# A change to a kernel

A Trainium2 kernel in raw Bass. Each change is traced through the code before it is run; then its result is given, and at the end why.

## The inputs

From the reference program:

~~~python
kernel_name = 'mk_decoder_postln_d2_seqx_r4_55ddc0'
~~~

The reference program's inputs, by name, type and shape:

~~~text
x: float32 [2, 1024, 256]
ctx_1024: float32 [2, 64, 256]
fside_BxSxS2_0: float32 [2, 1024, 64]
L0_attn_w_in: float32 [768, 256]
L0_attn_b_in: float32 [768]
L0_attn_conv_w: float32 [768, 3]
L0_attn_conv_b: float32 [768]
L0_attn_w1: float32 [64, 33]
L0_attn_b1: float32 [64]
L0_attn_w2: float32 [512, 64]
L0_attn_b2: float32 [512]
L0_attn_filt_bias: float32 [2, 256]
L0_attn_filt_decay: float32 [2, 256]
L0_attn_w_out: float32 [256, 256]
L0_attn_b_out: float32 [256]
L0_xattn_Wq: float32 [256, 256]
L0_xattn_bq: float32 [256]
L0_xattn_Wk: float32 [256, 256]
L0_xattn_bk: float32 [256]
L0_ffn_slot_init: float32 [64, 256]
L0_ffn_w1: float32 [512, 128]
L0_ffn_b1: float32 [128]
L0_ffn_w2: float32 [128, 64]
L0_ffn_b2: float32 [64]
L0_ffn_tau: float32 [1]
L0_ffn_Wih: float32 [768, 256]
L0_ffn_Whh: float32 [768, 256]
L0_ffn_bih: float32 [768]
L0_ffn_bhh: float32 [768]
L0_ffn_wq: float32 [256, 64]
L0_ffn_bq: float32 [64]
L0_ffn_wk: float32 [256, 64]
L0_ffn_bk: float32 [64]
L0_ffn_wv: float32 [256, 256]
L0_ffn_bv: float32 [256]
L0_ffn_ln_g: float32 [256]
L0_ffn_ln_b: float32 [256]
L0_ffn_wvp: float32 [256, 256]
L0_ffn_bvp: float32 [256]
L0_ffn_wo: float32 [256, 256]
L0_ffn_bo: float32 [256]
L1_attn_in_proj_w: float32 [768, 256]
L1_attn_in_proj_b: float32 [768]
L1_attn_out_proj_w: float32 [256, 256]
L1_attn_out_proj_b: float32 [256]
L1_xattn_Wq: float32 [256, 256]
L1_xattn_bq: float32 [256]
L1_xattn_Wk: float32 [256, 256]
L1_xattn_bk: float32 [256]
L1_xattn_Wv: float32 [256, 256]
L1_xattn_bv: float32 [256]
L1_xattn_beta_risk: float32 []
L1_xattn_beta_prio: float32 []
L1_xattn_beta_impl: float32 []
L1_ffn_gate_weight: float32 [32, 256]
L1_ffn_e_score_correction_bias: float32 [32]
L1_ffn_experts_gate_up: float32 [32, 256, 256]
L1_ffn_experts_down: float32 [32, 256, 128]
L1_ffn_shared_gate_w: float32 [256, 256]
L1_ffn_shared_up_w: float32 [256, 256]
L1_ffn_shared_down_w: float32 [256, 256]
~~~

## The kernel

This version passes the check below. Parts that the changes do not touch are left out, as marked.

~~~python
from contextlib import ExitStack
import math
import numpy as np
import concourse.bass as bass
from concourse import mybir
F32 = mybir.dt.float32
F32R = mybir.dt.float32r
ALU = mybir.AluOpType
ACT = mybir.ActivationFunctionType
AX = mybir.AxisListType
B, L, D = 2, 1024, 256
TOK = B * L
P = 128
TILES = TOK // P
UNITS = TILES // 2
GROUPS = TILES // 4
KD = D // P
BANK = 512
BLOCKS = L // P
# ... lines 20 to 38 left out
class Steps:
    def __init__(self, eng, sem):
        self.eng, self.sem, self.n = eng, sem, 0
    def mark(self, ins):
        ins.then_inc(self.sem, 1)
        self.n += 1
        return self.n
    def wait(self, value=None):
# ... lines 47 to 57 left out
def weights(nc, m, scope, tag, parts, flat=None):
    at = 0
# ... lines 60 to 84 left out
def cross_weights(nc, d, m, scope, layer):
# ... lines 86 to 94 left out
    sb = lambda n, shape: scope.enter_context(nc.sbuf_tensor(f"x{layer}_{n}", shape, F32))
# ... lines 96 to 99 left out
    w.widened, w.keys, w.keyed, w.folded, w.ready = (new_semaphore(nc, m, f"x{layer}_{n}") for n in (
        "widened", "keys", "keyed", "folded", "ready"))
def widen_bq(pool, m):
    for e in range(KD):
        pool.tensor_scalar(m.w_cross.bq[:, e, :], m.ones[:, :], col(m, f"x{m.w_cross.layer}_bq", e), 0.0,
                           ALU.mult, ALU.add).then_inc(m.w_cross.widened, 1)
# ... lines 106 to 114 left out
def copy_keys(a, m, bank):
    w, BK = m.w_cross, B * KEYS
    a.wait_ge(w.keys, 1)
    for e in range(KD):
        a.activation(w.KT[:, e, :], m.PS[:, bank, e * BK:(e + 1) * BK], ACT.Identity,
                     bias=col(m, f"x{w.layer}_bk", e)).then_inc(w.keyed, 1)
# ... lines 121 to 130 left out
        ins = t.matmul(m.PS[:, bank, KD * BK:(KD + 1) * BK], w.bq[:, e, :], w.KT[:, e, :], start=e == 0, stop=e == KD - 1)
    ins.then_inc(w.folded, 1)
def copy_folded(a, m, bank):
    w, BK = m.w_cross, B * KEYS
    a.wait_ge(w.folded, 1)
    a.activation(w.A[:, :, :], m.PS[:, bank, 0:(KD + 1) * BK].rearrange("p (k n) -> p k n", k=KD + 1),
                 ACT.Identity).then_inc(w.ready, 1)
def slot_weights(nc, d, m, scope):
    R = B * SLOTS
# ... lines 140 to 151 left out
def axis_weights(nc, d, m):
    fw, iv = (x[:, :, :, :].rearrange("p c z n -> p (c z n)") for x in (m.FW, m.IV))
    m.w_axis = weights(nc, m, None, "aa", (("w", [P, KD, 3 * D], chunks(d["a_inT"])),
                                           ("bias", [P, 3 * D], rows_of(d["a_in_b"]))), flat=fw)
    m.w_axis_out = weights(nc, m, None, "ao", (("w", [P, KD, D], chunks(d["a_outT"])),
                                               ("bias", [P, D], rows_of(d["a_out_b"]))), flat=iv)
def col(m, name, j=0, rows=P):
    at = COLS[name][0] + j
    return m.cols[0:rows, at:at + 1]
# ... lines 161 to 164 left out
def norm_state(nc, m, scope, tag):
    s = Record()
    s.st = scope.enter_context(nc.sbuf_tensor(f"{tag}_st", [P, 2, 2, 6], F32))
    s.mv = scope.enter_context(nc.sbuf_tensor(f"{tag}_mv", [P, UNITS, 2, 2], F32))
# ... lines 169 to 187 stand in the diff
def norm_root(a, m, s, u):
    a.wait_ge(s.stats, 2 * u + 2)
    a.activation(s.std[:, u, :], s.mv[:, u, :, 1], ACT.Sqrt, bias=m.eps[:, 0:1]).then_inc(s.root, 1)
def norm_scale(v, dve, s, u):
    v.wait_ge(s.root, u + 1)
# ... lines 193 to 206 stand in the diff
    for k in range(KD):
        for i in range(2):
            ins = t.transpose(out[:, k, i, :], m.X[:, 2 * u + i, k * P:(k + 1) * P], m.ident[:, :])
    ins.then_inc(s.turned, 1)
def norm_copy(a, m, s, u, banks):
    a.wait_ge(s.turned, u + 1)
    a.activation(m.XT[:, :, 2 * u * P:(2 * u + 2) * P],
                 m.PS[:, banks[u % 2], :].rearrange("p (k t) -> p k t", k=KD), ACT.Identity).then_inc(s.xt_done, 1)
def hyena_prepare(nc, d, m):
# ... lines 216 to 222 left out
    with ExitStack() as scope:
        sem = lambda n: new_semaphore(nc, m, f"pj_{n}")
        sb = lambda n, shape: scope.enter_context(nc.sbuf_tensor(f"pj_{n}", shape, F32))
        W, padded, taps = sb("w", [P, KD, 3 * D]), sb("padded", [P, 2, B, L + 2]), sb("taps", [P, 2, B, L])
        pe, w1, w2 = sb("pe", [EMB, L]), sb("w1", [EMB, 64]), sb("w2", [65, 2 * D])
        negt, rate, shift = sb("negt", [P, BLOCKS]), sb("rate", [P, 2 * D]), sb("shift", [P, 2 * D])
# ... lines 229 to 231 left out
        product, biased, centre, tapped, turned, placed = (sem(n) for n in (
# ... lines 233 to 237 left out
        with nc.Block(no_gpsimd_drain=True) as block:
            @block.sync
            def _(sp):
# ... lines 241 to 243 left out
                sp.dma_start(W[:, :, :], chunks(d["hy_w_inT"])).then_inc(loaded, 16)
                sp.dma_start(m.XT[:, :, 0:BANK], xT[:, :, 0:BANK]).then_inc(xt_loaded[0], 16)
# ... lines 246 to 252 left out
                sp.dma_start(shift[:, :], rows_of(d["hy_fbias"])).then_inc(out_loaded, 16)
                sp.dma_start(m.ident[:, :], d["ident"]).then_inc(loaded, 16)
# ... lines 255 to 263 left out
            def _(t):
                def project(c):
                    for g in range(GROUPS):
# ... lines 267 to 269 left out
                        if n >= 4:
                            t.wait_ge(biased, n - 3)
# ... lines 272 to 275 left out
                def turn(c):
                    t.wait_ge(tapped, 2 * c + 2)
                    for j in range(4):
# ... lines 279 to 283 left out
                        for i in range(4):
                            at = (4 * (j % 2) + i) * P
# ... lines 286 to 307 left out
            def _(a):
# ... lines 309 to 313 left out
                def bias(c):
                    for g in range(GROUPS):
# ... lines 316 to 318 left out
                        at = 1 + BANK * (g % 2)
# ... lines 320 to 328 left out
                for c in range(C):
# ... lines 330 to 335 left out
                    a.activation(taps[:, c % 2, :, :], padded[:, c % 2, :, 1:L + 1], ACT.Identity,
                                 bias=col(m, "conv_b", c), scale=col(m, "conv_w", 3 * c + 1)).then_inc(centre, 1)
            @block.vector
            def _(v):
# ... lines 340 to 348 left out
                def place(c):
                    for j in range(4):
                        v.wait_ge(turned, 4 * c + j + 1)
                        at = (j // 2) * D + (c % 2) * P
# ... lines 353 to 366 left out
                for a in range(BLOCKS):
                    v.wait_ge(drawn, a + 1)
                    v.wait_ge(decayed, a + 1)
                    v.tensor_tensor(H[:, a, :], m.PS[:, 4 + a % 4, :], decay[:, a % 4, :], ALU.mult).then_inc(filtered, 1)
# ... lines 371 to 379 left out
def hyena_convolve(nc, d, m):
    PAIRS = CLASSES // 2
# ... lines 382 to 393 left out
    with ExitStack() as scope:
        sem = lambda n: new_semaphore(nc, m, f"cv_{n}")
        sb = lambda n, shape: scope.enter_context(nc.sbuf_tensor(f"cv_{n}", shape, F32))
# ... lines 397 to 407 left out
        evens_scaled, odds_scaled, mixed, evened, odd_summed, folded, halves = (sem(n) for n in (
            "evens_scaled", "odds_scaled", "mixed", "evened", "odd_summed", "folded", "halves"))
# ... lines 410 to 414 left out
        with nc.Block(no_gpsimd_drain=True) as block:
# ... lines 416 to 419 left out
            def _(t):
                def complex_product(bank, M, c, re, im, sign):
                    plus, minus = (1, 2) if sign > 0 else (2, 1)
                    t.matmul(m.PS[:, bank, :], M[:, c, 0, :], re, start=True, stop=False)
                    t.matmul(m.PS[:, bank, :], M[:, c, minus, :], im, start=False, stop=True)
# ... lines 425 to 432 stand in the diff
                            t.wait_ge(products, 8 * (n - PAIRS) - 4 + 4 * i)
                        complex_product(2 * i, FW, c, U(n)[:, i, 0, :], U(n)[:, i, 1, :], -1).then_inc(spectra, 1)
                def inverse(r):
                    for i, c in enumerate(classes(r)):
# ... lines 437 to 450 left out
            def _(a):
                def scale_evens(tr):
# ... lines 453 to 455 left out
                    for dst, block_, factor in ((W4, 4, math.sqrt(0.5)), (S1, 6, sin(2, 0)), (C1, 6, cos(2, 0))):
                        if tr >= 2:
                            a.wait_ge(updated, remade(tr - 1, block_))
                        a.activation(dst, v(block_), ACT.Copy, scale=factor).then_inc(evens_scaled, 1)
                def scale_odds(k):
# ... lines 461 to 466 left out
                    for dst, block_, factor in ((OD[0], 1, cos(1, j)), (OD[1], 3, cos(3, j)),
                                                (OD[2], 1, -sin(1, j)), (OD[3], 3, -sin(3, j))):
                        a.activation(dst, v(block_), ACT.Copy, scale=factor).then_inc(odds_scaled, 1)
                def keep(n):
                    for i, c in enumerate(classes(n)):
                        a.wait_ge(spectra, 2 * n + i + 1)
                        for r in range(2):
                            a.activation(HS[:, c, r, :], m.PS[:, 2 * i + r, :], ACT.Identity).then_inc(kept, 1)
                def hold(r):
                    for i in range(2):
# ... lines 477 to 479 left out
                        for z in range(2):
                            a.activation(Z[:, i, z, :], m.PS[:, 4 + 2 * i + z, :], ACT.Identity).then_inc(held, 1)
# ... lines 482 to 551 left out
            def _(v):
# ... lines 553 to 616 left out
                def gather(k):
# ... lines 618 to 623 left out
                    for a, g, factor in firsts:
                        if new:
                            v.tensor_scalar(Y[:, a, :], G[g], factor, None, ALU.mult).then_inc(added, 1)
                        else:
                            v.scalar_tensor_tensor(Y[:, a, :], G[g], factor, Y[:, a, :], ALU.mult, ALU.add).then_inc(added, 1)
                    for n, (a, g, factor) in enumerate(seconds):
                        v.wait_ge(added, 15 * k + n + 1)
                        v.scalar_tensor_tensor(Y[:, a, :], G[g], factor, Y[:, a, :], ALU.mult, ALU.add).then_inc(added, 1)
# ... lines 632 to 635 left out
                def update(o):
                    v.wait_ge(added, 30 * (o + 1))
                    for a in UPDATES:
                        v.tensor_tensor(m.V[:, 2, a, :], Y[:, a, :], m.V[:, o, a, :], ALU.mult).then_inc(updated, 1)
# ... lines 640 to 644 left out
                for o in range(ORDERS):
                    at = PAIRS * (o + 1)
# ... lines 647 to 660 left out
def hyena_out(nc, d, m):
    banks = (4, 5)
    with ExitStack() as scope:
        sem = lambda n: new_semaphore(nc, m, f"ho_{n}")
        W, bias = buffers(m.w_hyena_out, "w bias")
        loaded, count = m.w_hyena_out.loaded, m.w_hyena_out.count
        s = norm_state(nc, m, scope, "ho")
        step, biased, vturned, vcopied = (sem(n) for n in ("step", "biased", "vturned", "vcopied"))
        xl = [sem(f"x{u}") for u in range(4)]
        x = d["x"].rearrange("(i p) d -> p i d", p=P)
        with nc.Block(no_gpsimd_drain=True) as block:
            @block.sync
            def _(sp):
                for g in range(4):
                    sp.dma_start(m.X[:, 4 * g:4 * g + 4, :], x[:, 4 * g:4 * g + 4, :]).then_inc(xl[g], 16)
                load(sp, m.w_cross)
            @block.gpsimd
            def _(pool):
                pool.wait_ge(loaded, count)
                for u in range(UNITS):
                    pool.wait_ge(xl[u // 2], 16)
                    xu = m.X[:, 2 * u:2 * u + 2, :]
                    pool.tensor_tensor(xu, xu, bias[:, :].unsqueeze(1).to_broadcast([P, 2, D]), ALU.add).then_inc(biased, 1)
                widen_bq(pool, m)
            @block.tensor
            def _(t):
                def turn(u):
# ... lines 688 to 690 left out
                    for k in range(KD):
                        for i in range(2):
                            at = b * D + k * P
                            ins = t.transpose(m.PS[:, 6 + u % 2, (2 * k + i) * P:(2 * k + i + 1) * P],
                                              m.V[:, 2, a + i, at:at + P], m.ident[:, :])
                    ins.then_inc(vturned, 1)
# ... lines 697 to 708 stand in the diff
                    if u < UNITS:
                        turn(u)
                    if 1 <= u <= UNITS:
                        project(u - 1)
# ... lines 713 to 719 stand in the diff
            @block.scalar
            def _(a):
                for u in range(UNITS + 3):
                    if u < UNITS:
                        a.wait_ge(vturned, u + 1)
                        a.activation(m.XT[:, :, 2 * u * P:(2 * u + 2) * P],
                                     m.PS[:, 6 + u % 2, :].rearrange("p (k t) -> p k t", k=KD),
                                     ACT.Identity).then_inc(vcopied, 1)
# ... lines 728 to 734 stand in the diff
                        copy_keys(a, m, 0)
                    if u == UNITS + 1:
                        copy_folded(a, m, 1)
            @block.vector
            def _(v):
# ... lines 740 to 749 stand in the diff
    turn_banks = (6, 7)
    with ExitStack() as scope:
        sem = lambda n: new_semaphore(nc, m, f"{tag}_{n}")
        sb = lambda n, shape: scope.enter_context(nc.sbuf_tensor(f"{tag}_{n}", shape, F32))
        ctxT, A = m.w_cross.by_name["ctxT"], m.w_cross.A
        loaded, count = m.w_cross.loaded, m.w_cross.count
        S, mx, den = sb("s", [P, GROUPS, 4, KEYS]), sb("mx", [P, GROUPS, 4]), sb("den", [P, GROUPS, 4])
        W, WT = sb("w", [P, TILES, BK]), sb("wT", [P, 2, BANK])
# ... lines 758 to 760 left out
        if layer:
            VAL = sb("val", [P, D])
            WvT, bv, beta, table = buffers(m.w_cross, "wvT bv beta table")
            biased, valued, betas, tabled = sem("biased"), sem("valued"), sem("betas"), sem("tabled")
        else:
            VAL, = buffers(m.w_cross, "val")
        with nc.Block(no_gpsimd_drain=True) as block:
# ... lines 768 to 777 left out
            def _(pool):
                if not layer:
                    pool.memset(W[:, :, :], 0.0).then_inc(zeroed, 1)
                else:
# ... lines 782 to 786 left out
                    pool.tensor_scalar(table[:, :, :], table[:, :, :], beta[:, 0:1], 0.0, ALU.mult, ALU.add).then_inc(tabled, 1)
                    pool.memset(W[:, :, :], 0.0).then_inc(zeroed, 1)
# ... lines 789 to 793 left out
            def _(t):
# ... lines 795 to 799 left out
                def scores(g):
# ... lines 801 to 803 left out
                    for i in range(4):
                        out = m.PS[:, g % 2, i * KEYS:(i + 1) * KEYS]
                        at = (4 * g + i) * P
                        for k in range(KD):
                            ins = t.matmul(out, m.XT[:, k, at:at + P], A[:, k, b * KEYS:(b + 1) * KEYS],
                                           start=k == 0, stop=k == KD - 1)
                    ins.then_inc(scored, 1)
                def attend(g):
                    t.wait_ge(weighted, g + 1)
                    if g >= 1:
                        t.wait_ge(wcopied, g)
                    for i in range(4):
                        ins = t.transpose(m.PS[:, 2, i * P:(i + 1) * P], W[:, 4 * g + i, :], m.ident[:, :])
                    ins.then_inc(wturned, 1)
# ... lines 818 to 828 stand in the diff
                    scores(g)
                if layer:
                    t.wait_ge(biased, 1)
                else:
                    t.wait_ge(loaded, count)
                for g in range(GROUPS + 2):
# ... lines 835 to 839 left out
                    if layer and g >= 2:
                        t.wait_ge(m.gate_loaded, 16)
                        t.wait_ge(shifted, GROUPS)
                        t.wait_ge(s.xt_done, 2 * g - 2)
                        gate_logits(t, m, g - 2, 0)
            @block.scalar
            def _(a):
# ... lines 847 to 852 left out
                for g in range(GROUPS + 2):
                    if g < GROUPS:
                        a.wait_ge(wturned, g + 1)
                        a.activation(WT[:, g % 2, :], m.PS[:, 2, :], ACT.Identity).then_inc(wcopied, 1)
                    if g >= 2:
                        for u in (2 * g - 4, 2 * g - 3):
                            norm_copy(a, m, s, u, turn_banks)
                        if layer:
                            a.wait_ge(s.xt_done, 2 * g - 2)
                            x_high(a, m, g - 2)
                    if 1 <= g <= GROUPS:
# ... lines 864 to 870 stand in the diff
                                 ACT.Sigmoid).then_inc(m.scored, 1)
            @block.vector
            def _(v):
                dve = Steps(v, step)
                if layer:
                    v.wait_ge(loaded, count)
                    v.wait_ge(valued, 1)
                    v.tensor_tensor(VAL[:, :], m.PS[:, 3, 0:D], bv[:, :], ALU.add).then_inc(biased, 1)
                    v.wait_ge(tabled, 1)
                v.wait_ge(m.w_cross.ready, 1)
                def shift(g):
# ... lines 882 to 887 left out
                    if layer:
                        dve.chain(v.scalar_tensor_tensor(sg, raw, float(D) ** -0.5, table[:, 4 * g:4 * g + 4, :],
                                                         ALU.mult, ALU.add))
                    dve.chain(v.tensor_reduce(mx[:, g, :], raw, AX.X, ALU.max))
                    v.tensor_tensor(sg, raw, mx[:, g, :].unsqueeze(2).to_broadcast([P, 4, KEYS]),
                                    ALU.subtract).then_inc(shifted, 1)
                def weigh(g):
                    v.wait_ge(raised, g + 1)
                    sg, b = S[:, g, :, :], g // 2
                    dve.chain(v.tensor_reduce(den[:, g, :], sg, AX.X, ALU.add))
                    dve.chain(v.reciprocal(den[:, g, :], den[:, g, :]))
                    v.tensor_tensor(W[:, 4 * g:4 * g + 4, b * KEYS:(b + 1) * KEYS], sg,
                                    den[:, g, :].unsqueeze(2).to_broadcast([P, 4, KEYS]), ALU.mult).then_inc(weighted, 1)
                for g in range(GROUPS):
                    shift(g)
                v.wait_ge(zeroed, 1)
                weigh(0)
# ... lines 905 to 915 stand in the diff
        m.AT = scope.enter_context(nc.sbuf_tensor("AT", [P, TOK], F32))
        m.SO = scope.enter_context(nc.sbuf_tensor("SO", [P, D], F32))
        for part in SLOT_PARTS:
            part(nc, d, m)
def slot_route(nc, d, m):
    with ExitStack() as scope:
        sem = lambda n: new_semaphore(nc, m, f"sr_{n}")
        sb = lambda n, shape: scope.enter_context(nc.sbuf_tensor(f"sr_{n}", shape, F32))
        w1, w1m, w2, b2, slots, tau = buffers(m.w_route, "w1 w1m w2 b2 slots tau")
        loaded, count = m.w_route.loaded, m.w_route.count
        mean, bias = sb("mean", [P, KD]), sb("bias", [P, 1])
        h, lg, rest = sb("h", [P, 2, BANK]), sb("lg", [P, 2, 4, SLOTS]), sb("rest", [P, 2, 4, SLOTS])
        top, ex, den = sb("top", [P, 2, 4, 8]), sb("ex", [P, 2, 4, SLOTS]), sb("den", [P, 2, 4])
        zeroed, step, summed, meaned, biasing, biased, hidden, active, routed, shifted, raised, weighted, turned, copied = (
            sem(n) for n in ("zeroed", "step", "summed", "meaned", "biasing", "biased", "hidden", "active",
                             "routed", "shifted", "raised", "weighted", "turned", "copied"))
        tau_step = sem("tau")
        with nc.Block(no_gpsimd_drain=True) as block:
# ... lines 934 to 940 left out
            def _(t):
# ... lines 942 to 944 left out
                ins.then_inc(summed, 1)
# ... lines 946 to 964 left out
                def collect(g):
# ... lines 966 to 968 left out
                    else:
                        t.wait_ge(biased, 1)
                    for i in range(4):
                        ins = t.transpose(m.PS[:, 4, i * P:(i + 1) * P], m.AL[:, 4 * g + i, :], m.ident[:, :])
                    ins.then_inc(turned, 1)
                    for i in range(4 * g, 4 * g + 4):
                        first, last = i == 0, i == TILES - 1
# ... lines 976 to 1042 left out
def slot_update(nc, d, m):
    R = B * SLOTS
    with ExitStack() as scope:
        sem = lambda n: new_semaphore(nc, m, f"su_{n}")
        sb = lambda n, shape: scope.enter_context(nc.sbuf_tensor(f"su_{n}", shape, F32))
# ... lines 1048 to 1053 left out
        AB, ABT, y, st, mv, std = sb("ab", [P, R]), sb("abT", [P, R]), sb("y", [P, D]), sb("st", [P, 6]), sb("mv", [P, 2]), sb("std", [P, 1])
# ... lines 1055 to 1060 left out
        with nc.Block(no_gpsimd_drain=True) as block:
# ... lines 1062 to 1118 left out
            def _(a):
# ... lines 1120 to 1129 left out
                for n, (dst, bias) in enumerate(((qT, "f_bq"), (kT, "f_bk"))):
                    a.activation(dst[:, :], m.PS[0:64, 5, n * R:(n + 1) * R], ACT.Identity, bias=col(m, bias, 0, 64)).then_inc(made["qk"], 1)
                a.wait_ge(made["top"], 1)
                a.activation(ex[:, :], m.PS[:, 3, 0:SLOTS], ACT.Exp, bias=mx[:, 0:1], scale=0.125, accum_out=sm[:, 0:1]).then_inc(made["exps"], 1)
                a.wait_ge(made["ab_turned"], 1)
                a.activation(ABT[:, :], m.PS[:, 0, 0:R], ACT.Identity).then_inc(made["abT"], 1)
                a.wait_ge(made["stats"], 1)
                a.activation(std[:, :], mv[:, 1:2], ACT.Sqrt, bias=m.eps[:, 0:1]).then_inc(made["root"], 1)
# ... lines 1138 to 1140 left out
            def _(v):
# ... lines 1142 to 1145 left out
                v.tensor_scalar(si[:, :], m.PS[:, 6, 0:D], den[:, 0:1], None, ALU.mult).then_inc(made["si"], 1)
# ... lines 1147 to 1163 left out
                v.tensor_scalar(mx[:, :], mx[:, :], -0.125, None, ALU.mult).then_inc(made["top"], 1)
# ... lines 1165 to 1167 left out
                for b in range(B):
                    part = slice(b * SLOTS, (b + 1) * SLOTS)
                    v.tensor_scalar(AB[part, part], ex[part, :], sm[part, 0:1], None, ALU.mult).then_inc(made["ab"], 1)
# ... lines 1171 to 1174 left out
                v.bn_aggr(mv[:, :], st[:, :]).then_inc(made["stats"], 1)
                v.wait_ge(made["root"], 1)
                dve.chain(v.reciprocal(std[:, :], std[:, :]))
                v.wait_ge(made["stats"], 1)
                dve.chain(v.tensor_scalar(y[:, :], y[:, :], mv[:, 0:1], std[:, 0:1], ALU.subtract, ALU.mult))
                dve.chain(tt(y[:, :], y[:, :], ln_g[:, :], ALU.mult))
# ... lines 1181 to 1185 left out
                v.tensor_copy(m.SO[:, :], m.PS[:, 3, 0:D])
def slot_out(nc, d, m):
    banks = (4, 5)
    with ExitStack() as scope:
        s = norm_state(nc, m, scope, "so")
        step = new_semaphore(nc, m, "so_step")
        with nc.Block(no_gpsimd_drain=True) as block:
            @block.tensor
            def _(t):
# ... lines 1195 to 1204 stand in the diff
            @block.scalar
            def _(a):
                norm_scalar_side(a, m, s, banks)
            @block.vector
            def _(v):
                norm_vector_side(v, Steps(v, step), m, s)
SLOT_PARTS = [slot_route, slot_update, slot_out]
def norm_scalar_step(a, m, s, u, banks):
# ... lines 1213 to 1219 stand in the diff
    for u in range(UNITS + 2):
        norm_scalar_step(a, m, s, u, banks)
# ... lines 1222 to 1230 stand in the diff
        OT = outer.enter_context(nc.sbuf_tensor("OT", [P, KD, TOK], F32))
        with ExitStack() as scope:
            sem = lambda n: new_semaphore(nc, m, f"aa_{n}")
            sb = lambda n, shape: scope.enter_context(nc.sbuf_tensor(f"aa_{n}", shape, F32))
            W, bias = buffers(m.w_axis, "w bias")
# ... lines 1236 to 1239 left out
            step, projected, biased, shifted, raised, weighted, mixed, attended, turned, copied = (sem(n) for n in (
                "step", "projected", "biased", "shifted", "raised", "weighted", "mixed", "attended", "turned", "copied"))
            OTv = OT[:, :, :].rearrange("p k (s j t) -> p k s j t", s=B, j=J)
            with nc.Block(no_gpsimd_drain=True) as block:
# ... lines 1244 to 1248 left out
                def _(t):
                    def project(j):
                        if j >= 2:
                            t.wait_ge(biased, 3 * (j - 1))
                        at = 3 * (j % 2)
# ... lines 1254 to 1261 left out
                    def turn(j):
# ... lines 1263 to 1269 left out
                        ins.then_inc(turned, 1)
# ... lines 1271 to 1277 left out
                def _(a):
                    for j in range(J + 3):
                        if j < J:
                            a.wait_ge(shifted, j + 1)
                            a.activation(S[:, j % 3], S[:, j % 3], ACT.Exp, scale=float(HD) ** -0.5).then_inc(raised, 1)
                        if j >= 3:
                            a.wait_ge(turned, j - 2)
                            a.activation(OTv[:, :, :, j - 3, :], m.PS[:, 6 + (j - 3) % 2, :].rearrange("p (k s t) -> p k s t", k=KD, s=B),
                                         ACT.Identity).then_inc(copied, 1)
                @block.gpsimd
                def _(pool):
                    for j in range(J):
# ... lines 1290 to 1292 left out
                        for s in range(B):
                            pool.tensor_tensor(pv[:, s, :, :].rearrange("p t (h c) -> p t h c", h=HEADS),
                                               S[:, j % 3, s, :, :].unsqueeze(3).to_broadcast([P, B, HEADS, HD]),
                                               val[:, j % 3, :, :].rearrange("p t (h c) -> p t h c", h=HEADS), ALU.mult).then_inc(mixed, 1)
                        pool.wait_ge(mixed, 2 * (j + 1))
                        if j >= 3:
                            pool.wait_ge(turned, j - 2)
                        pool.tensor_tensor(out[:, j % 3], pv[:, :, 0, :], pv[:, :, 1, :], ALU.add).then_inc(attended, 1)
                @block.vector
                def _(v):
                    dve = Steps(v, step)
                    v.wait_ge(loaded, count)
                    def score(j):
# ... lines 1306 to 1309 left out
                        v.tensor_tensor(qk[:, q, :, :], m.PS[:, 3 * q:3 * q + 2, :],
                                        bias[:, 0:2 * D].unsqueeze(1).to_broadcast([P, B, 2 * D]), ALU.add).then_inc(biased, 2)
                        v.tensor_tensor(val[:, j % 3, :, :], m.PS[:, 3 * q + 2, :].rearrange("p (s n) -> p s n", s=B),
                                        bias[:, 2 * D:].unsqueeze(1).to_broadcast([P, B, D]), ALU.add).then_inc(biased, 1)
                        v.wait_ge(biased, 3 * (j + 1))
# ... lines 1315 to 1323 left out
                    def weigh(j):
# ... lines 1325 to 1328 left out
                        v.tensor_tensor(S[:, j % 3], S[:, j % 3], den[:, q, :, :].unsqueeze(2).to_broadcast([P, B, B, HEADS]),
                                        ALU.mult).then_inc(weighted, 1)
# ... lines 1331 to 1336 left out
def axis_out(nc, d, m, OT):
    banks = (4, 5)
    with ExitStack() as scope:
        sem = lambda n: new_semaphore(nc, m, f"ao_{n}")
        W, bias = buffers(m.w_axis_out, "w bias")
        loaded, count = m.w_axis_out.loaded, m.w_axis_out.count
        s = norm_state(nc, m, scope, "ao")
        step, biased = sem("step"), sem("biased")
        with nc.Block(no_gpsimd_drain=True) as block:
            @block.gpsimd
            def _(pool):
                pool.wait_ge(loaded, count)
                for u in range(UNITS):
                    xu = m.X[:, 2 * u:2 * u + 2, :]
                    pool.tensor_tensor(xu, xu, bias[:, :].unsqueeze(1).to_broadcast([P, 2, D]), ALU.add).then_inc(biased, 1)
                widen_bq(pool, m)
            @block.tensor
            def _(t):
                t.wait_ge(loaded, count)
# ... lines 1356 to 1367 stand in the diff
                    if u == 2:
                        make_keys(t, m, 6)
                    if u == 4:
                        fold_queries(t, m, 7)
            @block.scalar
            def _(a):
                for u in range(UNITS + 2):
# ... lines 1375 to 1377 left out
                    if u == 4:
                        copy_folded(a, m, 7)
            @block.vector
            def _(v):
# ... lines 1382 to 1391 stand in the diff
    m.GU, m.DN = [sb(f"gu{h}", [P, KD, 2 * P]) for h in range(2)], [sb(f"dn{h}", [P, D]) for h in range(2)]
    m.GUS = [[sb(f"gu{h}{z}", [P, KD, 2 * P], F32R) for z in ("high", "low")] for h in range(2)]
    m.DNS = [[sb(f"dn{h}{z}", [P, D], F32R) for z in ("high", "low")] for h in range(2)]
    m.gate, m.score = sb("gate", [P, KD, EXPERTS]), sb("score", [P, TILES, EXPERTS])
# ... lines 1396 to 1409 left out
def x_high(a, m, g):
    part = slice(g * BANK, (g + 1) * BANK)
    a.activation(m.XS[0][:, :, part], m.XT[:, :, part], ACT.Copy).then_inc(m.x_high, 1)
# ... lines 1413 to 1423 left out
def experts(nc, d, m):
# ... lines 1425 to 1429 left out
    with ExitStack() as scope:
        sem = lambda n: new_semaphore(nc, m, f"ex_{n}")
        sb = lambda n, shape, dt=F32: scope.enter_context(nc.sbuf_tensor(f"ex_{n}", shape, dt))
# ... lines 1433 to 1435 left out
        ebias, biased_score = sb("ebias", [P, EXPERTS]), sb("biased", [P, TILES, EXPERTS])
# ... lines 1437 to 1442 left out
        with nc.Block(no_gpsimd_drain=True) as block:
            @block.sync
            def _(sp):
                sp.dma_start(ebias[:, :], rows_of(d["e_bias"])).then_inc(loaded, 16)
                with sp.Fori(1, ROUNDS) as it:
                    for h in range(2):
# ... lines 1449 to 1455 stand in the diff
            def _(pool):
                x_low(pool, m, GROUPS - 1)
                with pool.Fori(1, ROUNDS) as it:
# ... lines 1459 to 1461 left out
            def _(t):
                def gate_up(it, u, first=False):
# ... lines 1464 to 1466 left out
                    if not first:
# ... lines 1468 to 1501 left out
            def _(a):
# ... lines 1503 to 1511 left out
                def turn(it, first=False, last=False):
                    for u in range(UPR):
# ... lines 1514 to 1518 left out
                        if u == 0 and not first:
                            next_weights(it, 1)
                        if u == GROUPS and not last:
                            next_weights(it + 1, 0)
                silu(0, 0)
                turn(0, first=True)
                with a.Fori(1, ROUNDS - 1) as it:
                    turn(it)
                turn(ROUNDS - 1, last=True)
                for u in range(UNITS + 1):
# ... lines 1529 to 1535 stand in the diff
                def product(it, u):
                    v.wait_ge(silu_done, it * UPR + (u + 1))
                    v.tensor_tensor(H[:, u % 2, :], m.PS[:, 2 + u % 2, :], SI[:, u % 2, :], ALU.mult).then_inc(prod_done, 1)
# ... lines 1539 to 1542 left out
                def accumulate(it, u, half, shared=False):
# ... lines 1544 to 1546 left out
                    for i in (2 * half, 2 * half + 1):
                        x = m.X[:, 4 * g + i, :]
# ... lines 1549 to 1566 left out
                def route(n):
# ... lines 1568 to 1598 left out
                    elif n == 6:
                        dve.chain(v.tensor_scalar(den[:, :], den[:, :], 1e-20, None, ALU.add))
                        dve.chain(v.reciprocal(den[:, :], den[:, :]))
                        dve.chain(v.tensor_scalar(den[:, :], den[:, :], 2.5, None, ALU.mult))
                        dve.chain(v.tensor_tensor(C[:, :, :], m.score[:, :, :],
                                                  den[:, :].unsqueeze(2).to_broadcast([P, TILES, EXPERTS]), ALU.mult))
                v.sem_inc(acc_done, 2)
                dve.mark(v.memset(group[:, :, GROUPS_E:12], LOW))
                dve.mark(v.memset(masked[:, :, EXPERTS:EXPERTS + 2], LOW))
# ... lines 1608 to 1615 left out
                        unit(it, u)
                for u in range(UPR):
                    unit(ROUNDS - 1, u, last=True)
                    if u >= GROUPS:
# ... lines 1620 to 1630 stand in the diff
        m.semaphores = []
        sb = lambda n, shape: mem.enter_context(nc.sbuf_tensor(n, shape, F32))
        m.X, m.XT = sb("X", [P, TILES, D]), sb("XT", [P, KD, TOK])
        m.ident, m.cols, m.eps, m.ones = sb("ident", [P, P]), sb("cols", [P, NCOLS]), sb("eps", [P, 1]), sb("ones", [P, P])
        m.PS = mem.enter_context(nc.psum_tensor("PS", [P, 8, BANK], F32))
        m.FW, m.IV = sb("FW", [P, CLASSES, 3, P]), sb("IV", [P, CLASSES, 3, P])
        with ExitStack() as hyena:
            m.transforms_loaded = new_semaphore(nc, m, "transforms_loaded")
            m.V = hyena.enter_context(nc.sbuf_tensor("V", [P, 3, BLOCKS, B * D], F32))
            m.H = m.X[:, :, :].rearrange("p i d -> p (i d)").rearrange("p (a n) -> p a n", n=BANK)
# ... lines 1641 to 1674 left out
def kernel(**inputs):
# ... lines 1676 to 1679 left out
    for name, source in (("b_in", "L0_attn_b_in"), ("conv_b", "L0_attn_conv_b"), ("hy_b1", "L0_attn_b1"),
                         ("x0_bq", "L0_xattn_bq"), ("x0_bk", "L0_xattn_bk"), ("f_b1", "L0_ffn_b1"),
                         ("f_bq", "L0_ffn_bq"), ("f_bk", "L0_ffn_bk"), ("x1_bq", "L1_xattn_bq"), ("x1_bk", "L1_xattn_bk")):
        at, n = COLS[name]
        part = g[source].reshape(n, -1).T
        cols[:part.shape[0], at:at + n] = part
    at, n = COLS["conv_w"]
# ... lines 1687 to 1716 left out
~~~

## The check

Each version is built for the chip and then run in the instruction-level simulator with its race detector on. The run must end, and the outputs must be finite and agree with the reference within bounds. A version can fail by a data race, a semaphore race, a deadlock, NaN or inf, wrong values, a read of memory that it has not written, or a refusal by the build. The simulator fills memory that was never written with NaN and refuses most reads of bytes that still belong to an earlier tile. The race detector takes semaphore waits and drains, with what follows from them, as order. Queue order serves between TensorE's matmuls and transposes, except in the row-tile case below; on another engine it does not order a compute instruction's write after an earlier compute instruction's read, whatever the distance. It also counts as data races, when nothing orders them, two engines on one PSUM bank and 32-partition quadrant, reads included; two matmuls from different row tiles of one tiling mode into one bank and quadrant; and two Pool instructions in which different Q7 cores both read or both write the same 16 partitions, the cores being counted from each operand's start partition. A wait on an engine's compute instruction covers its earlier compute instructions. Most reads of SBUF or PSUM bytes last written under another tensor's name are refused, padding included.

## Change 1, to the kernel above

~~~diff
--- before.py
+++ after.py
@@ -169,19 +169,22 @@
     s.std = scope.enter_context(nc.sbuf_tensor(f"{tag}_std", [P, UNITS, 2], F32))
     s.rstd = scope.enter_context(nc.sbuf_tensor(f"{tag}_rstd", [P, UNITS, 2], F32))
     s.shift = scope.enter_context(nc.sbuf_tensor(f"{tag}_shift", [P, UNITS, 2], F32))
-    s.out_done, s.summed, s.stats, s.root, s.scaled, s.normed, s.turned, s.xt_done = (
+    s.out_done, s.stats, s.root, s.scaled, s.normed_first, s.normed_second, s.turned, s.xt_done = (
         new_semaphore(nc, m, f"{tag}_{n}") for n in
-        ("out_done", "summed", "stats", "root", "scaled", "normed", "turned", "xt_done"))
+        ("out_done", "stats", "root", "scaled", "normed_first", "normed_second", "turned", "xt_done"))
     return s
-def norm_sum(v, dve, m, s, u, bank, first=lambda: None):
-    x = m.X[:, 2 * u:2 * u + 2, :]
+def wait_normed(eng, s, units):
+    eng.wait_ge(s.normed_first, units)
+    eng.wait_ge(s.normed_second, units)
+def add_residual(t, m, s, u, i, bank, start=False):
+    return t.matmul(m.PS[:, bank, i * D:(i + 1) * D], m.ident[:, :], m.X[:, 2 * u + i, :], start=start, stop=True)
+def norm_source(m, u, i, bank):
+    return m.X[:, 2 * u + i, :] if bank is None else m.PS[:, bank, i * D:(i + 1) * D]
+def norm_stats(v, dve, m, s, u, bank):
     if bank is not None:
         v.wait_ge(s.out_done, u + 1)
-        first()
-        v.tensor_tensor(x, m.PS[:, bank, :].rearrange("p (i d) -> p i d", i=2), x, ALU.add).then_inc(s.summed, 1)
-        v.wait_ge(s.summed, u + 1)
     for i in range(2):
-        dve.mark(v.bn_stats(s.st[:, u % 2, i, :], m.X[:, 2 * u + i, :]))
+        dve.mark(v.bn_stats(s.st[:, u % 2, i, :], norm_source(m, u, i, bank)))
     dve.wait()
     for i in range(2):
         v.bn_aggr(s.mv[:, u, i, :], s.st[:, u % 2, i, :]).then_inc(s.stats, 1)
@@ -193,14 +196,16 @@
     dve.chain(v.reciprocal(s.rstd[:, u, :], s.std[:, u, :]))
     v.scalar_tensor_tensor(s.shift[:, u, :], s.mv[:, u, :, 0], -1.0, s.rstd[:, u, :],
                            ALU.mult, ALU.mult).then_inc(s.scaled, 1)
-def norm_apply(a, m, s, u):
+def norm_first(v, m, s, u, bank):
+    v.wait_ge(s.scaled, u + 1)
+    v.tensor_scalar(m.X[:, 2 * u, :], norm_source(m, u, 0, bank), s.rstd[:, u, 0:1], s.shift[:, u, 0:1],
+                    ALU.mult, ALU.add).then_inc(s.normed_first, 1)
+def norm_second(a, m, s, u, bank):
     a.wait_ge(s.scaled, u + 1)
-    for i in range(2):
-        x = m.X[:, 2 * u + i, :]
-        a.activation(x, x, ACT.Identity, bias=s.shift[:, u, i:i + 1],
-                     scale=s.rstd[:, u, i:i + 1]).then_inc(s.normed, 1)
+    a.activation(m.X[:, 2 * u + 1, :], norm_source(m, u, 1, bank), ACT.Identity, bias=s.shift[:, u, 1:2],
+                 scale=s.rstd[:, u, 1:2]).then_inc(s.normed_second, 1)
 def norm_turn(t, m, s, u, banks):
-    t.wait_ge(s.normed, 2 * u + 2)
+    wait_normed(t, s, u + 1)
     if u >= 2:
         t.wait_ge(s.xt_done, u - 1)
     out = m.PS[:, banks[u % 2], :].rearrange("p (k i t) -> p k i t", k=KD, i=2)
@@ -425,8 +430,8 @@
                     t.matmul(m.PS[:, bank + 1, :], M[:, c, 0, :], im, start=True, stop=False)
                     return t.matmul(m.PS[:, bank + 1, :], M[:, c, plus, :], re, start=False, stop=True)
                 def forward(n):
-                    t.wait_ge(halves, 4 * (n + 1))
                     for i, c in enumerate(classes(n)):
+                        t.wait_ge(halves, 4 * n + 2 * i + 2)
                         if 0 < n <= PAIRS:
                             t.wait_ge(kept, 4 * n - 2 + 2 * i)
                         elif n > PAIRS:
@@ -697,12 +702,14 @@
                 def project(u):
                     t.wait_ge(vcopied, u + 1)
                     if u >= 4:
-                        t.wait_ge(s.summed, u - 3)
+                        wait_normed(t, s, u - 3)
+                    t.wait_ge(biased, u + 1)
                     for i in range(2):
                         for k in range(KD):
-                            ins = t.matmul(m.PS[:, u % 4, i * D:(i + 1) * D],
-                                           m.XT[:, k, (2 * u + i) * P:(2 * u + i + 1) * P], W[:, k, :],
-                                           start=k == 0, stop=k == KD - 1)
+                            t.matmul(m.PS[:, u % 4, i * D:(i + 1) * D],
+                                     m.XT[:, k, (2 * u + i) * P:(2 * u + i + 1) * P], W[:, k, :],
+                                     start=k == 0, stop=False)
+                        ins = add_residual(t, m, s, u, i, u % 4)
                     ins.then_inc(s.out_done, 1)
                 t.wait_ge(loaded, count)
                 for u in range(UNITS + 3):
@@ -713,7 +720,7 @@
                     if u >= 3:
                         norm_turn(t, m, s, u - 3, banks)
                     if u == UNITS:
-                        t.wait_ge(s.summed, UNITS - 2)
+                        wait_normed(t, s, UNITS - 2)
                         make_keys(t, m, 0)
                     if u == UNITS + 1:
                         fold_queries(t, m, 1)
@@ -728,7 +735,7 @@
                     if 1 <= u <= UNITS:
                         norm_root(a, m, s, u - 1)
                     if 2 <= u <= UNITS + 1:
-                        norm_apply(a, m, s, u - 2)
+                        norm_second(a, m, s, u - 2, (u - 2) % 4)
                     if u >= 3:
                         norm_copy(a, m, s, u - 3, banks)
                     if u == UNITS:
@@ -740,10 +747,10 @@
                 dve = Steps(v, step)
                 for u in range(UNITS + 1):
                     if u < UNITS:
-                        v.wait_ge(biased, u + 1)
-                        norm_sum(v, dve, m, s, u, u % 4)
+                        norm_stats(v, dve, m, s, u, u % 4)
                     if u >= 1:
                         norm_scale(v, dve, s, u - 1)
+                        norm_first(v, m, s, u - 1, (u - 1) % 4)
 def cross_attend(nc, d, m, layer):
     BK = B * KEYS
     tag = f"x{layer}"
@@ -818,11 +825,12 @@
                     t.wait_ge(wcopied, g + 1)
                     for u in (2 * g, 2 * g + 1):
                         if u >= 3:
-                            t.wait_ge(s.summed, u - 2)
+                            wait_normed(t, s, u - 2)
                         for i in range(2):
                             at = (2 * (u % 2) + i) * P
-                            ins = t.matmul(m.PS[:, 3 + u % 3, i * D:(i + 1) * D], WT[:, g % 2, at:at + P], VAL[:, :],
-                                           start=True, stop=True)
+                            t.matmul(m.PS[:, 3 + u % 3, i * D:(i + 1) * D], WT[:, g % 2, at:at + P], VAL[:, :],
+                                     start=True, stop=False)
+                            ins = add_residual(t, m, s, u, i, 3 + u % 3)
                         ins.then_inc(s.out_done, 1)
                 t.wait_ge(m.w_cross.ready, 1)
                 for g in range(GROUPS):
@@ -864,7 +872,7 @@
                         for u in (2 * g - 2, 2 * g - 1):
                             norm_root(a, m, s, u)
                         for u in (2 * g - 2, 2 * g - 1):
-                            norm_apply(a, m, s, u)
+                            norm_second(a, m, s, u, 3 + u % 3)
                 if layer:
                     a.wait_ge(m.logits, GROUPS)
                     a.activation(m.score[:, :, :], m.PS[:, 0, :].rearrange("p (i e) -> p i e", i=TILES),
@@ -905,11 +913,13 @@
                 weigh(1)
                 for g in range(GROUPS):
                     for u in (2 * g, 2 * g + 1):
-                        norm_sum(v, dve, m, s, u, 3 + u % 3)
+                        norm_stats(v, dve, m, s, u, 3 + u % 3)
                     if g + 2 < GROUPS:
                         weigh(g + 2)
                     for u in (2 * g, 2 * g + 1):
                         norm_scale(v, dve, s, u)
+                    for u in (2 * g, 2 * g + 1):
+                        norm_first(v, m, s, u, 3 + u % 3)
 def slot_mixer(nc, d, m):
     with ExitStack() as scope:
         m.AL = scope.enter_context(nc.sbuf_tensor("AL", [P, TILES, B * SLOTS], F32))
@@ -1195,10 +1205,11 @@
                 for u in range(UNITS + 2):
                     if u < UNITS:
                         if u >= 4:
-                            t.wait_ge(s.summed, u - 3)
+                            wait_normed(t, s, u - 3)
                         for i in range(2):
                             at = (2 * u + i) * P
-                            ins = t.matmul(m.PS[:, u % 4, i * D:(i + 1) * D], m.AT[:, at:at + P], m.SO[:, :], start=True, stop=True)
+                            t.matmul(m.PS[:, u % 4, i * D:(i + 1) * D], m.AT[:, at:at + P], m.SO[:, :], start=True, stop=False)
+                            ins = add_residual(t, m, s, u, i, u % 4)
                         ins.then_inc(s.out_done, 1)
                     if u >= 2:
                         norm_turn(t, m, s, u - 2, banks)
@@ -1213,7 +1224,7 @@
     if u < UNITS:
         norm_root(a, m, s, u)
     if 1 <= u <= UNITS:
-        norm_apply(a, m, s, u - 1)
+        norm_second(a, m, s, u - 1, (u - 1) % 4)
     if u >= 2:
         norm_copy(a, m, s, u - 2, banks)
 def norm_scalar_side(a, m, s, banks):
@@ -1222,9 +1233,10 @@
 def norm_vector_side(v, dve, m, s):
     for u in range(UNITS + 1):
         if u < UNITS:
-            norm_sum(v, dve, m, s, u, u % 4)
+            norm_stats(v, dve, m, s, u, u % 4)
         if u >= 1:
             norm_scale(v, dve, s, u - 1)
+            norm_first(v, m, s, u - 1, (u - 1) % 4)
 def axis_attend(nc, d, m):
     J = TILES // B
     with ExitStack() as outer:
@@ -1356,12 +1368,14 @@
                 for u in range(UNITS + 2):
                     if u < UNITS:
                         if u >= 4:
-                            t.wait_ge(s.summed, u - 3)
+                            wait_normed(t, s, u - 3)
+                        t.wait_ge(biased, u + 1)
                         for i in range(2):
                             at = (2 * u + i) * P
                             for k in range(KD):
-                                ins = t.matmul(m.PS[:, u % 4, i * D:(i + 1) * D], OT[:, k, at:at + P], W[:, k, :],
-                                               start=k == 0, stop=k == KD - 1)
+                                t.matmul(m.PS[:, u % 4, i * D:(i + 1) * D], OT[:, k, at:at + P], W[:, k, :],
+                                         start=k == 0, stop=False)
+                            ins = add_residual(t, m, s, u, i, u % 4)
                         ins.then_inc(s.out_done, 1)
                     if u >= 2:
                         norm_turn(t, m, s, u - 2, banks)
@@ -1382,10 +1396,10 @@
                 dve = Steps(v, step)
                 for u in range(UNITS + 1):
                     if u < UNITS:
-                        v.wait_ge(biased, u + 1)
-                        norm_sum(v, dve, m, s, u, u % 4)
+                        norm_stats(v, dve, m, s, u, u % 4)
                     if u >= 1:
                         norm_scale(v, dve, s, u - 1)
+                        norm_first(v, m, s, u - 1, (u - 1) % 4)
 def expert_weights(nc, m, mem):
     sb = lambda n, shape, dt=F32: mem.enter_context(nc.sbuf_tensor(n, shape, dt))
     m.XS = [sb(f"XT_{z}", [P, KD, TOK], F32R) for z in ("high", "low")]
@@ -1449,7 +1463,7 @@
                         sp.wait_ge(m.w_split[h], 2 * it)
                         load_expert(sp, d, m, it, h)
                 for u in range(0, UNITS, 2):
-                    sp.wait_ge(s.normed, 2 * u + 4)
+                    wait_normed(sp, s, u + 2)
                     sp.dma_start(out[:, 2 * u:2 * u + 4, :], m.X[:, 2 * u:2 * u + 4, :]).then_inc(stored, 16)
                 sp.wait_ge(stored, 16 * UNITS // 2)
             @block.gpsimd
@@ -1529,7 +1543,7 @@
                     if u < UNITS:
                         norm_root(a, m, s, u)
                     if u >= 1:
-                        norm_apply(a, m, s, u - 1)
+                        norm_second(a, m, s, u - 1, None)
             @block.vector
             def _(v):
                 dve = Steps(v, step)
@@ -1620,11 +1634,12 @@
                         g = u - GROUPS
                         v.wait_ge(acc_done, ROUNDS * UPR - UPR + u + 3)
                         for n in (2 * g, 2 * g + 1):
-                            norm_sum(v, dve, m, s, n, None)
+                            norm_stats(v, dve, m, s, n, None)
                     if u >= UPR - 2:
                         done = UNITS // 2 if u == UPR - 2 else UNITS
                         for n in range(done - UNITS // 2, done):
                             norm_scale(v, dve, s, n)
+                            norm_first(v, m, s, n, None)
 def build(nc, d):
     with ExitStack() as mem:
         m = Record()
~~~

### Trace

1. Hunks in order.
- `norm_state`: `summed` and `normed` go; `normed_first`, `normed_second`, `wait_normed`, `add_residual` (identity matmul of `m.X` into PSUM) and `norm_source` come. `norm_stats` runs `bn_stats` on PSUM.
- `norm_apply` splits into `norm_first` (VectorE, tile `2u`) and `norm_second` (ScalarE, tile `2u+1`). `norm_turn` uses `wait_normed`.
- `forward(n)`: the `halves` wait moves inside the class loop.
- `hyena_out`: `project` gains `biased` and the residual, banks `u % 4`; `make_keys` wait; scalar and vector sides.
- `cross_attend`: the same, banks `3 + u % 3`.
- `slot_out`, `norm_scalar_step`, `norm_vector_side`: banks `u % 4`.
- `axis_out`: as `hyena_out`.
- `experts`: store wait, and `bank=None` on both engines.

2. `forward(n)`, the first changed code to run. The new wait is `halves >= 4n + 2i + 2`. For n=0 this gives 2 (i=0) and 4 (i=1); for n=1, 6 and 8. The last value equals the old `4 * (n + 1)`. Class i=0 now starts after two increments and reads `U(n)[:, 0, 0, :]` and `U(n)[:, 0, 1, :]`. Do the first two increments of each four belong to i=0, and do they come from one engine? The lines that increment `halves` are left out, so the verdict cannot rest on this hunk.

3. Accumulation in `hyena_out.project(u)`, with D=256, KD=2, UNITS=8. For i=0: k=0 `start=True` into columns 0:256 of bank `u % 4`, k=1 adds, `add_residual` with `start=False` adds `ident.T @ X[:, 2u, :]`. For i=1: k=0 `start=True` into columns 256:512. Does the second start spoil the first group? The Trainium skill, page "PSUM — Partial Sum Buffer", states that `first_mm` clears the written-bits of the whole bank but not the data. Group i=0 is complete by then, and matmuls complete in program order, so columns 0:256 keep their sum. Operands are fp32 `[128,128]` and `[128,256]` in SBUF, with the output inside one bank: legal.

4. The read of `m.X` by TensorE. Pool writes `xu` and increments `biased` once per unit, after `xl[u // 2] >= 16`. `t.wait_ge(biased, u + 1)` gives 1 at u=0, 5 at u=4, 8 at u=7, matching eight increments from one engine. The later overwrite of `m.X[:, 2u, :]` by `norm_first` follows `out_done >= u + 1` through `norm_stats` and `scaled`; `norm_second` follows it through `scaled`. `out_done` sits on the last `add_residual`, so the matmul read is finished before either write.

5. Bank reuse on TensorE in `hyena_out`. `project(4)` writes bank 0 after `wait_normed(t, s, 1)`, which covers both readers of unit 0; `project(7)` writes bank 3 after value 4, covering unit 3. `make_keys(t, m, 0)` follows `wait_normed(6)`, covering unit 4 on bank 0 and unit 5 on bank 1 for `fold_queries`. The `bn_stats` reads precede `norm_first` on the same engine, and a wait covers earlier instructions. These writes are ordered.

6. Could the new waits form a cycle? TensorE at trip u=5 runs `project(4)`, needing `normed_second >= 1`. ScalarE issues `norm_second(0)` at its trip 2, behind `vturned >= 3` (TensorE trip 2), `norm_root(1)` needing `stats >= 4`, from `norm_stats(1)`, needing `out_done >= 2` (TensorE trip 2), and `scaled >= 1`. All come from earlier TensorE trips. At trip 8, `wait_normed(6)` needs `norm_second(5)` at ScalarE trip 7, behind `vturned >= 8` and `stats >= 14`, which needs `project(6)` from TensorE trip 7. Every chain points backwards.

7. The two new readers of one bank, `hyena_out`, unit 0. VectorE at trip u=1 runs `norm_scale(0)`, whose last instruction does `.then_inc(s.scaled, 1)`, and then `norm_first(v, m, s, 0, 0)`:
`v.wait_ge(s.scaled, u + 1)`, then `v.tensor_scalar(m.X[:, 0, :], m.PS[:, 0, 0:256], ...)`.
ScalarE at trip u=2 runs `norm_second(a, m, s, 0, 0)`:
`a.wait_ge(s.scaled, u + 1)`, then `a.activation(m.X[:, 1, :], m.PS[:, 0, 256:512], ...)`.
A bank is 512 fp32 columns, so both operands lie in bank 0, on all 128 partitions, hence all four quadrants. Is either read ordered after the other?

8. ScalarE's waits before `norm_second(0)`: `vturned >= 3`, `stats >= 4`, `scaled >= 1`. `stats` reaches 4 in `norm_stats(1)`, which VectorE issues at trip 1 before `norm_scale(0)` and `norm_first(0)`. `scaled` reaches 1 on the instruction just before `norm_first(0)`. `vturned >= 3` comes from `turn(2)`. Three lines of `turn` are left out, but the diff does not touch them, so they cannot name `normed_first`. The first printed TensorE wait on that semaphore is `norm_turn(0)` at trip 3, after `turn(2)`. The next VectorE increment after `norm_first(0)` is `stats` in `norm_stats(2)`, values 5 and 6, which ScalarE awaits only at trip 3. Nothing puts the ScalarE read after the VectorE read.

9. The other direction. VectorE's waits before `norm_first(0)` are `out_done >= 2`, `root >= 1`, its own `step`, and `scaled >= 1`. `root` reaches 1 at ScalarE trip 1, before `norm_second(0)`. VectorE never waits on `normed_second`. So the pair is unordered. The Trainium skill, page "PSUM — Partial Sum Buffer", warns that a ScalarE read with a VectorE read on one bank and quadrant collides even at disjoint columns, and the check counts that pairing as a data race, reads included.

10. Middle and last units. Unit 4, bank 0: ScalarE trip 6 awaits `stats >= 12` and `scaled >= 5`; VectorE trip 5 runs `norm_stats(5)`, `norm_scale(4)`, then `norm_first(4)`. The same gap holds. Unit 7, bank 3: ScalarE trip 9 awaits only `scaled >= 8` before `norm_second(7)`; `norm_first(7)` follows that increment on VectorE. Each of the eight units carries the unordered pair.

11. Remaining places. `cross_attend`: unit 0 on bank 3 has `norm_second(0)` behind `scaled >= 1`, while `norm_first(0)` comes after both `norm_scale` calls, again unordered. Its reuse wait at u=3, `wait_normed(1)`, needs unit 0, finished in group 0 of VectorE and at trip g=1 of ScalarE, behind `wturned >= 2`, which TensorE raises before this wait, so it can be met. `slot_out` and `axis_out` repeat the pair on banks `u % 4`. `experts` has `bank=None`: VectorE writes tile `2n`, ScalarE tile `2n+1`, disjoint SBUF bytes. The store at u=0 awaits value 2 for tiles 0 to 3, and at u=6 value 8 for tiles 12 to 15, which is correct.

12. Legality and space. `tensor_scalar` and `bn_stats` each take one tensor input from PSUM; the two pointer scalars are fp32 in SBUF. No tensor is added. The semaphore count per `norm_state` stays eight.

13. Weighing. In `hyena_out` the accumulation, the `m.X` accesses and the bank reuse close on printed waits, and no cycle appears. The `halves` wait runs earlier, in `hyena_convolve`, but cannot be decided from printed lines. The VectorE and ScalarE reads of one bank are unordered on every schedule, first at bank 0 for unit 0 of `hyena_out`. The run is expected to stop there with a data race of the PSUM bank-conflict kind.

Verdict before the run: it fails with a data race (chance of passing: 4 in 100).

### Result

The version failed with a data race.

~~~text
PsumBankConflict: PSUM bank conflict (core 0): Activation READ(PS) and the earlier DVE READ(PS) both use PSUM bank 0, partitions 0-31, and nothing orders them: the earlier instruction is DVE instruction #352 and engine Activation is only synchronized with DVE instructions through #351.
Prior Instruction I-1788 : DVE TensorScalarPtr wait:S[ho_scaled]>=1 out=[dt.float32@X_set:[[4096, 128], [1, 256]]] in=[dt.float32@PS_set:[[4096, 128], [1, 256]], dt.float32@ho_rstd_set:[[16, 128], [1, 1]], dt.float32@ho_shift_set:[[16, 128], [1, 1]]] op0=AluOpType.mult reverse0=False op1=AluOpType.add reverse1=False apply_transpose=False is_tensor_scalar_addr=False is_scalar_tensor_tensor=False is_tensor_tensor_scan=False negate_second_output=False  update:S[ho_normed_first]++1
Current Instruction I-1711 : ACT Activation wait:S[ho_scaled]>=1 out=[dt.float32@X_set+256:[[4096, 128], [1, 256]]] in=[dt.float32@PS_set+256:[[4096, 128], [1, 256]], dt.float32@ho_shift_set+1:[[16, 128], [1, 1]], dt.float32@ho_rstd_set+1:[[16, 128], [1, 1]], 0] func=ActivationFunctionType.Identity  update:S[ho_normed_second]++1
~~~

## Trying a fix

Steps 7 to 11 found this: I-1788 is `norm_first(0)`, DVE #352; I-1711 is `norm_second(0)`, whose `ho_scaled` wait covers DVE only through #351. The repair tried here orders the two reads; the shared helper mends every caller, including banks `3 + u % 3`.

~~~diff
--- before.py
+++ after.py
@@ -202,5 +202,5 @@
                     ALU.mult, ALU.add).then_inc(s.normed_first, 1)
 def norm_second(a, m, s, u, bank):
-    a.wait_ge(s.scaled, u + 1)
+    a.wait_ge(s.normed_first, u + 1)
     a.activation(m.X[:, 2 * u + 1, :], norm_source(m, u, 1, bank), ACT.Identity, bias=s.shift[:, u, 1:2],
                  scale=s.rstd[:, u, 1:2]).then_inc(s.normed_second, 1)
~~~

`normed_first` reaches u + 1 only when VectorE has finished its read of the bank, and that instruction follows `scaled`, so `rstd` and `shift` stay covered. The new risk is a cycle, but `norm_first` needs only roots that ScalarE issues before the matching `norm_second`, also in `cross_attend` and `experts`. Bank reuse still awaits both counts. What remains is a second fault in later phases that the first one hid. Chance of passing: 88 in 100.

The patched version passed the check.

The patched run passed, so the check confirms the order; it was not run on a chip. The patch cures the fault: ScalarE's read now follows VectorE's, and both halves of the split stay. It gives up the overlap of the two applications of one unit, also in `experts`, where `bank=None` needs no such order. The forecast's "needs only roots" is false: `norm_first(0)` in `hyena_out` also stands behind `norm_stats(1)`, which awaits `out_done`. In `cross_attend` it also follows `weigh(2)`, which awaits `raised`, and the lines that increment `raised` there are left out; that no cycle arises there is known only from the passed run.

## Why change 1 failed

The rule stands in the check: two engines on one bank and quadrant need an order, reads included. The Trainium skill, page "PSUM — Partial Sum Buffer", agrees: such a collision raises status 1004 and mostly returns wrong data, so on a chip wrong data would be expected where the reads overlap (not run). Before the change, `norm_apply` read `m.X` in SBUF, on ScalarE alone.

The trace in hindsight. Steps 7 to 9 decided it. One detail of step 8 is false: the next VectorE increments after `norm_first(0)` are on `step`, through `dve.mark` on the `bn_stats` of `norm_stats(2)`, and `stats` comes only after them. No printed ScalarE line waits on `step`, so the conclusion of step 8 stands. Step 1 is too loose where it calls the `cross_attend` hunks the same as those of `hyena_out`, and `axis_out` as `hyena_out`: `cross_attend` gains no `biased` wait, and the wait before `make_keys` changes in `hyena_out` alone; the verdict does not rest on this. Step 2 left the moved `halves` wait open because the incrementing lines are left out; the patched version keeps that wait and passed, so the checker accepted it, which settles nothing about the chip. Step 8 rested partly on three left-out lines of `turn`; the message confirms that they supply no such order. The pairs of steps 10 and 11 were not reported in the failing run, which stopped at unit 0; the patched version orders them through the same helper.

To carry over. When a change puts accesses of two engines, reads included, on one PSUM bank and quadrant, check that waits or drains, directly or through other engines, put one access after the other. A shared wait on a common producer and disjoint columns give no such order by themselves.
